# A change to a kernel

A Trainium2 kernel in raw Bass. Each change is traced through the code before it is run; then its result is given, and at the end why.

## The inputs

The reference program's inputs, by name, type and shape:

~~~text
x: float32 [12500, 256]
src: int32 [212500]
dst: int32 [212500]
edge_weight: float32 [212500]
L0_ffn_gamma: float32 [256]
L0_ffn_beta: float32 [256]
L0_ffn_Wr: float32 [256, 8]
L0_ffn_br: float32 [8]
L0_ffn_W1: float32 [8, 256, 512]
L0_ffn_b1: float32 [8, 512]
L0_ffn_W2: float32 [8, 512, 256]
L0_ffn_b2: float32 [8, 256]
~~~

## The kernel

This version passes the check below. Parts that the changes do not touch are left out, as marked.

~~~python
import numpy as np
import concourse.bass as bass
from concourse import mybir
from contextlib import ExitStack
F32 = mybir.dt.float32
F32R = mybir.dt.float32r
BF16 = mybir.dt.bfloat16
I32 = mybir.dt.int32
U32 = mybir.dt.uint32
ALU = mybir.AluOpType
ACT = mybir.ActivationFunctionType
AX = mybir.AxisListType
P = 128
N, D = 12500, 256
NEDGE = 212500
E, H = 8, 512
EPS = 1e-5
KD, KH = D // P, H // P
EROWS, ECOLS = 125, NEDGE // 125
EBLK = -(-ECOLS // P)
ELAST = ECOLS - (EBLK - 1) * P
PICK = 8
ROUNDS = -(-EBLK * EROWS // PICK)
G = 7
TILES = -(-N // P)
GROUPS = TILES // G
PARTS = ((0, 4), (4, G))
LAST = N - (TILES - 1) * P
CAP = (TILES + 1) * P
NT = 204
SPARE = NT - 2 * N // P
SLOTS = E * CAP + SPARE * P
META = 4
ROW = D + META
OUT_ROWS = N + P
ZB = 4
def wait_from(engine, sem, value):
    if not isinstance(value, int) or value > 0:
        engine.wait_ge(sem, value)
def used(g, s):
    return G * g + max(s - 1, 0)
def wait_apart(engine, sem, value, apart):
    engine.wait_ge(sem, value)
    engine.sem_inc(apart, 1)
X_STEPS = 26
STATS_STEPS = 26
ROUTE_STEPS = 16
PLACE_STEPS = 10
class Steps:
    def __init__(self, engine, sem, start):
        self.engine, self.sem, self.start, self.n = engine, sem, start, 0
    def did(self, ins):
        ins.then_inc(self.sem, 1)
        self.n += 1
    def wait(self, apart=None):
        self.engine.wait_ge(self.sem, self.start + self.n)
        if apart is not None:
            self.engine.sem_inc(apart, 1)
    def then(self, ins):
        self.did(ins)
        self.wait()
def build(nc, x, src, dst, edge_weight, gamma, beta, Wr, br, W1, b1, W2, b2, out):
    ctx = ExitStack()
    with ctx:
        def sb(name, shape, dt):
            return ctx.enter_context(nc.sbuf_tensor(name, shape, dt))
        def sem(name):
            return ctx.enter_context(nc.semaphore(name))
        slots = nc.dram_tensor("slots", [SLOTS, ROW], F32, kind="Internal").ap()
        w1h = sb("w1h", [P, E, KD, H], F32R)
        w1l = sb("w1l", [P, E, KD, H], F32R)
        w2h = sb("w2h", [P, E, KH, D], F32R)
        w2l = sb("w2l", [P, E, KH, D], F32R)
        b1p = sb("b1p", [P, H], BF16)
        b2p = sb("b2p", [P, D], BF16)
        pick_e = sb("pick_e", [P, E, P], BF16)
        XG = G * D
        arena_x = sb("arena_x", [P, 3 * XG], F32)
        xg = [arena_x[:, b * XG:(b + 1) * XG].rearrange("p (s d) -> p s d", s=G) for b in range(2)]
        xn = arena_x[:, 2 * XG:3 * XG].rearrange("p (s d) -> p s d", s=G)
        stage = [arena_x[:, i * H:(i + 1) * H] for i in range(2)]
        scaled = [arena_x[:, 2 * H:3 * H], arena_x[:, 2 * XG + 4 * D:2 * XG + 4 * D + H]]
        betb = arena_x[:, 3 * H:3 * H + KD * P].rearrange("p (k m) -> p k m", k=KD)
        table_id = arena_x[:, XG:XG + KD * D].rearrange("p (k d) -> p k d", k=KD)
        newer = arena_x[:, XG + KD * D:XG + 2 * KD * D].bitcast(I32).rearrange("p (k d) -> p k d", k=KD)
        hot_s = [arena_x[:, XG + (4 + i) * D:XG + (5 + i) * D] for i in range(2)]
        later = [arena_x[:, XG + 6 * D + i * P:XG + 6 * D + (i + 1) * P] for i in range(2)]
        hot_d = [arena_x[:, 2 * XG + 2 * i * D:2 * XG + 2 * (i + 1) * D].rearrange("p (a d) -> p a d", a=2) for i in range(2)]
        arena_z = sb("arena_z", [P, 2 * G * ROW], F32)
        ECT = EBLK * EROWS
        keyT = arena_z[:, 0:ECT]
        diag_key = arena_z[:, ECT:ECT + PICK * P].rearrange("p (j n) -> p j n", j=PICK)
        zg = [arena_z[:, b * G * ROW:(b + 1) * G * ROW].rearrange("p (s d) -> p s d", s=G) for b in range(2)]
        arena_s = sb("arena_s", [P, 2 * ECT], F32)
        score = arena_s[:, 0:ECT]
        junk = arena_s[:, ECT:2 * ECT]
        edge_no = junk.bitcast(I32)
        raw = [arena_x[0:EROWS, 0:ECOLS], arena_x[0:EROWS, ECOLS:2 * ECOLS]]
# ... lines 99 to 103 left out
        bpart = arena_s[0:E, 9 * D:9 * D + 3 * (H + D) // 2].bitcast(BF16).rearrange("e (q n) -> e q n", q=3)
# ... lines 105 to 107 left out
        EO = 4 * D + ZB * ROW
# ... lines 109 to 114 left out
        before = sb("before", [P, P], BF16)
# ... lines 116 to 120 left out
        gam = sb("gam", [P, KD], F32)
# ... lines 122 to 126 left out
        bet_e = sb("bet_e", [P, KD, E, E], F32)
        b1row = sb("b1row", [E, H], F32)
        b2row = sb("b2row", [E, D], F32)
# ... lines 130 to 184 left out
        psum = ctx.enter_context(nc.psum_tensor("psum", [P, 8, 512], F32))
        bank = [psum[:, i, :] for i in range(8)]
# ... lines 187 to 189 left out
        pool_passed = sem("pool_passed")
# ... lines 191 to 201 left out
        diag_ready = sem("diag_ready")
        rows_ready = sem("rows_ready")
        hot_ready = sem("hot_ready")
        new_ready = sem("new_ready")
        merged = sem("merged")
        table_ready = sem("table_ready")
        stage_in = [sem(f"stage_in{i}") for i in range(2)]
        w_high = sem("w_high")
        w_scaled = sem("w_scaled")
        w_low = sem("w_low")
        w_read = sem("w_read")
        b_zeroed = sem("b_zeroed")
        bias_mm = sem("bias_mm")
        bias_step = sem("bias_step")
        bias_split = sem("bias_split")
        bias_in = sem("bias_in")
        lbias_mm = sem("lbias_mm")
        lbias_ready = sem("lbias_ready")
        wrg_ready = sem("wrg_ready")
        scratch_ready = sem("scratch_ready")
        x_in = [[sem(f"x_in{i}_{h}") for h in range(2)] for i in range(2)]
        x1_out = [sem(f"x1_out{h}") for h in range(2)]
# ... lines 224 to 246 left out
        tables_ready = sem("tables_ready")
# ... lines 248 to 266 left out
        def _(sp):
# ... lines 268 to 270 left out
            with nc.allow_non_contiguous_dma(reason="two values a partition"):
                sp.dma_start(gam[:, :], gamma.rearrange("(k p) -> p k", p=P)).then_inc(small_in, 16)
                sp.dma_start(bet[:, :], beta.rearrange("(k p) -> p k", p=P)).then_inc(small_in, 16)
            sp.dma_start(brb[:, :], br.rearrange("(a e) -> a e", a=1).to_broadcast([P, E])).then_inc(small_in, 16)
            sp.dma_start(b1row[:, :], b1).then_inc(small_in, 16)
            sp.dma_start(b2row[:, :], b2).then_inc(small_in, 16)
            sp.wait_ge(block_turned, EBLK)
            def load_w1(e):
                for k in range(KD):
                    wait_from(sp, w_read, 2 * e - 1 + k)
                    wait_from(sp, w_high, 4 * e - 2 + 2 * k)
                    sp.dma_start(stage[k], W1[bass.ds(e, 1), k * P:(k + 1) * P, :].rearrange("a p h -> p (a h)")).then_inc(stage_in[k], 16)
            load_w1(0)
            with sp.Fori(1, E) as e:
                load_w1(e)
            with sp.Fori(0, E) as e:
                for k in range(2):
                    if k == 0:
                        sp.wait_ge(w_read, 2 * E)
                        sp.wait_ge(w_high, 4 * E)
                    sp.wait_ge(w_low, 2 * e + 2 * E - 1 + k)
                    sp.dma_start(stage[k].rearrange("p (k d) -> p k d", k=2),
                                 W2[bass.ds(e, 1), 2 * k * P:2 * (k + 1) * P, :].rearrange("a (k p) d -> p (a k) d", p=P)).then_inc(stage_in[k], 16)
            def load_x(g, b, h, full=True):
                lo, hi = PARTS[h]
                if full or h == 0:
                    sp.dma_start(xg[b][:, lo:hi, :], x_tiled[:, bass.ds(g * G + lo, hi - lo), :]).then_inc(x_in[b][h], 16)
                else:
                    sp.dma_start(xg[b][:, lo:hi - 1, :], x_tiled[:, g * G + lo:g * G + hi - 1, :]).then_inc(x_in[b][h], 16)
                    sp.dma_start(xg[b][0:LAST, G - 1, :], x[(TILES - 1) * P:N, :]).then_inc(x_in[b][h], 16)
            def turn_over(g, b, load=True, full=True):
                for h, (lo, hi) in enumerate(PARTS):
                    sp.wait_ge(g_added, G * g + hi)
                    sp.dma_start(out_tiled[:, bass.ds(g * G + lo, hi - lo), :], x1g[:, lo:hi, :]).then_inc(x1_out[h], 16)
                    if load:
                        load_x(g + 2, b, h, full)
            sp.wait_ge(w_low, 4 * E)
            for h in range(2):
                load_x(0, 0, h)
            sp.wait_ge(table_ready, 1)
            for h in range(2):
                load_x(1, 1, h)
            sp.wait_ge(bias_split, 1)
            sp.wait_ge(b_zeroed, 1)
            for q in range(3):
                sp.dma_start(b1p[q * E:(q + 1) * E, :], bpart[:, q, 0:H]).then_inc(bias_in, 16)
                sp.dma_start(b2p[q * E:(q + 1) * E, :], bpart[:, q, H:H + D]).then_inc(bias_in, 16)
            with sp.Fori(0, GROUPS // 2 - 2) as i:
                for u in range(2):
                    turn_over(2 * i + u, u)
            turn_over(GROUPS - 4, 0)
            turn_over(GROUPS - 3, 1, full=False)
            turn_over(GROUPS - 2, 0, load=False)
            lo, hi = PARTS[1]
            sp.wait_ge(g_added, G * GROUPS)
            sp.dma_start(out_tiled[:, (GROUPS - 1) * G:(GROUPS - 1) * G + lo, :], x1g[:, 0:lo, :]).then_inc(x1_out[0], 16)
            sp.dma_start(out_tiled[:, (GROUPS - 1) * G + lo:TILES - 1, :], x1g[:, lo:G - 1, :]).then_inc(x1_out[1], 16)
            sp.dma_start(out[(TILES - 1) * P:N, :], x1g[0:LAST, G - 1, :]).then_inc(x1_out[1], 16)
            sp.wait_ge(s_const, 4)
            sp.dma_start(out[N:OUT_ROWS, :], filler[:, 0:D]).then_inc(filled, 16)
            sp.dma_start(slots[E * CAP:SLOTS, :].rearrange("(n p) d -> p n d", p=P),
                         filler[:, :].unsqueeze(1).to_broadcast([P, SPARE, ROW])).then_inc(filled, 16)
            sp.wait_ge(tables_ready, 1)
            for e in range(E):
                r = sp.value_load(tail_i[0:1, e:e + 1], min_val=0, max_val=E * CAP)
                sp.dma_start(slots[bass.ds(r, P), :], filler[:, :]).then_inc(filled, 16)
            sp.wait_ge(filled, 16 * (E + 2))
            for b in range(2):
                sp.wait_ge(sent[b], 16 * 2 * G * GROUPS // 2)
            def load_z(i, u):
                r = sp.value_load(tile_i[0:1, 1, bass.ds(4 * i + u, 1)], min_val=0, max_val=SLOTS - P)
                sp.dma_start(zin[u % ZB][:, :], slots[bass.ds(r, P), :]).then_inc(z_in[u % ZB], 16)
            sp.wait_ge(bias_in, 6 * 16)
            for u in range(ZB):
                load_z(0, u)
# ... lines 346 to 351 left out
        def _(pool):
# ... lines 353 to 357 left out
            pool.memset(pick_e[:, :, :], 0.0)
            pool.memset(before[:, :], 1.0).then_inc(s_const, 1)
            pool.wait_ge(s_const, 3)
            pool.affine_select(out=ident[:, :], in_=ident[:, :], compare_op=ALU.not_equal, fill=1.0,
# ... lines 362 to 367 left out
            pool.memset(b2p[:, :], 0.0)
            pool.memset(b1p[:, :], 0.0).then_inc(b_zeroed, 1)
            for q in range(3):
                pool.affine_select(out=pick_e[:, :, :], in_=pick_e[:, :, :], compare_op=ALU.not_equal, fill=1.0,
# ... lines 372 to 379 left out
            pool.iota(iota_d[:, :], pattern=[[1, D]], base=0, channel_multiplier=0, allow_small_or_imprecise_dtypes=True)
            pool.iota(iota_e[:, :], pattern=[[1, E]], base=0, channel_multiplier=0, allow_small_or_imprecise_dtypes=True)
            pool.iota(first_e[:, :], pattern=[[-1, E]], base=E, channel_multiplier=0, allow_small_or_imprecise_dtypes=True)
            pool.iota(base_e[:, :], pattern=[[CAP, E]], base=0, channel_multiplier=0, allow_small_or_imprecise_dtypes=True)
            pool.iota(rowok[:, :], pattern=[[0, 1]], base=0, channel_multiplier=1, allow_small_or_imprecise_dtypes=True)
            pool.iota(tok[:, :], pattern=[[P, G]], base=0, channel_multiplier=1, allow_small_or_imprecise_dtypes=True).then_inc(s_const, 1)
            def low(c, target, full, high):
                wait_apart(pool, w_high, c, pool_passed)
                pool.tensor_tensor(target, full, high, ALU.subtract).then_inc(w_low, 1)
            pool.wait_ge(block_turned, EBLK)
            pool.memset(table_id[:, :, :], 0.0).then_inc(scratch_ready, 1)
            def fetch(r):
                wait_apart(pool, wanted_ready, r + 1, pool_passed)
                for j in range(PICK):
                    pool.indirect_dma_start(pw[:, j:j + 1], None, edge_weight.rearrange("(n a) -> n a", a=1),
                                            bass.IndirectOffsetOnAxis(ap=wanted[:, j:j + 1], axis=0)).then_inc(weights_in, 16)
            fetch(0)
            with pool.Fori(0, E) as e:
                for k in range(KD):
                    low(4 * e + 2 * k + 2, w1l[:, bass.ds(e, 1), k, :].rearrange("p a h -> p (a h)"), scaled[k],
                        w1h[:, bass.ds(e, 1), k, :].rearrange("p a h -> p (a h)").bitcast(F32))
            with pool.Fori(0, E) as e:
                for k in range(2):
                    low(4 * E + 2 * e + k + 1, w2l[:, bass.ds(e, 1), 2 * k:2 * k + 2, :].rearrange("p a k d -> p (a k d)"), stage[k],
                        w2h[:, bass.ds(e, 1), 2 * k:2 * k + 2, :].rearrange("p a k d -> p (a k d)").bitcast(F32))
            pool.wait_ge(n_max_ready, 1)
            most = pool.value_load(n_max[0:1, 0:1], min_val=0, max_val=ECT)
            with pool.If(most > PICK):
                with pool.Fori(1, ROUNDS) as r:
                    with pool.If(most > PICK * r):
                        fetch(r)
            def send(g, b, full=True):
                wait_apart(pool, routed, g + 1, pool_passed)
                for s in range(G):
                    n = P if full or s < G - 1 else LAST
                    for k in range(2):
                        pool.indirect_dma_start(slots[:, :], bass.IndirectOffsetOnAxis(ap=pos[b][0:n, k, s:s + 1], axis=0),
                                                zg[b][0:n, s, :], None).then_inc(sent[b], 16)
# ... lines 418 to 422 left out
            def scatter_add(i, u):
                wait_apart(pool, y_ready[u], i + 1, pool_passed)
                if isinstance(i, int):
                    wait_from(pool, y_out[1 - u], 16 * (i + u))
                else:
                    wait_apart(pool, y_out[1 - u], 16 * (i + u), pool_passed)
                pool.indirect_dma_start(out[:, :], bass.IndirectOffsetOnAxis(ap=yid[u][:, 0:1], axis=0),
                                        ysb[u][:, :], None, compute_op=ALU.add).then_inc(y_out[u], 16)
            for h in range(2):
                pool.wait_ge(x1_out[h], 16 * (GROUPS + h))
            pool.wait_ge(filled, 16 * (E + 2))
            for u in range(2):
# ... lines 435 to 441 left out
        def _(pe):
            def wide(b, n):
                return bank[b][:, 0:n]
# ... lines 445 to 451 left out
            pe.wait_ge(n_edge_ready, 1)
            nc.tensor.transpose(bank[5][0:1, 0:P], n_edge[:, :], ident[:, :]).then_inc(n_edge_turned, 1)
            pe.wait_ge(wrg_ready, 1)
            for k in range(KD):
                last = nc.tensor.matmul(bank[6][:, 0:E], betb[:, k, :], wr[:, k, :], start=(k == 0), stop=(k == KD - 1))
            last.then_inc(lbias_mm, 1)
            for e in range(E):
                for k in range(KD):
                    pe.wait_ge(stage_in[k], 16 * e + 16)
                    nc.tensor.matmul(bank[7][0:E, :], bet_e[:, k, e, :], stage[k], start=(e + k == 0),
                                     stop=(e == E - 1 and k == KD - 1)).then_inc(w_read, 1)
            pe.wait_ge(n_max_ready, 1)
            most = pe.value_load(n_max[0:1, 0:1], min_val=0, max_val=ECT)
            def picks(r):
                pe.wait_ge(diag_ready, r + 1)
                for q in range(2):
                    nc.tensor.matmul(bank[q], ones[:, :], diag_key[:, 4 * q:4 * q + 4, :].rearrange("p j n -> p (j n)"), start=True, stop=True)
                    last = nc.tensor.matmul(bank[2 + q], ones[:, :], diag_no[:, 4 * q:4 * q + 4, :].rearrange("p j n -> p (j n)"), start=True, stop=True)
                last.then_inc(rows_ready, 1)
                for j in range(PICK):
                    pe.wait_ge(hot_ready, PICK * r + j + 1)
                    for m in range(KD):
                        last = nc.tensor.matmul(bank[4 * (1 - j % 2) + m], hot_s[j % 2][:, m * P:(m + 1) * P],
                                                hot_d[j % 2].rearrange("p a n -> p (a n)"), start=True, stop=True)
                    last.then_inc(new_ready, 1)
            picks(0)
            with pe.If(most > PICK):
                with pe.Fori(1, ROUNDS) as r:
                    with pe.If(most > PICK * r):
                        picks(r)
            def turn_x(g, s):
                c = G * g + s
                pe.wait_ge(xn_ready, c + 1)
                for k in range(KD):
                    last = nc.tensor.transpose(bank[s % 2][:, k * P:(k + 1) * P], xn[:, s, k * P:(k + 1) * P], ident[:, :])
                last.then_inc(xT_mm, 1)
            def edge_product(g, s):
                c = G * g + s
                pe.wait_ge(xT_ready, c + 1)
                wait_from(pe, g_added, used(g, s))
                for k in range(KD):
                    last = nc.tensor.matmul(bank[2 + s % 2][:, 0:D], xT[s % 2][:, k * P:(k + 1) * P], table[:, k, :],
                                            start=(k == 0), stop=(k == KD - 1))
                last.then_inc(g_ready, 1)
            def turn_z(g, s, b):
                pe.wait_ge(z_ready, G * g + s + 1)
                for k in range(KD):
                    last = nc.tensor.transpose(bank[4 + s % 2][:, k * P:(k + 1) * P], zg[b][:, s, k * P:(k + 1) * P], ident[:, :])
                last.then_inc(zT_mm, 1)
            def logits(g, s):
                pe.wait_ge(zT_ready, G * g + s + 1)
                for k in range(KD):
                    last = nc.tensor.matmul(bank[6][:, s * E:(s + 1) * E], zT[s % 2][:, k * P:(k + 1) * P], wrg[:, k, :],
                                            start=(k == 0), stop=(k == KD - 1))
                last.then_inc(logits_ready, 1)
            def ranks(g):
                pe.wait_ge(chosen_ready, g + 1)
                o = bank[7][:, 0:G * E].rearrange("p (e s) -> p e s", e=E)
                nc.tensor.matmul(o, before[:, :], chosen[:, :, 1:G + 1], start=True, stop=False)
                nc.tensor.matmul(o, onesb[:, :], earlier[:, :, 0:G],
                                 start=False, stop=True).then_inc(rank_ready, 1)
            def group(g, b, x_side=True, z_side=True, older=True):
                if x_side:
                    turn_x(g, 0)
                    turn_x(g, 1)
                    edge_product(g, 0)
                    turn_x(g, 2)
                    edge_product(g, 1)
                    turn_x(g, 3)
                if older:
                    ranks(g - 2)
                if z_side:
                    turn_z(g - 1, 0, 1 - b)
                    turn_z(g - 1, 1, 1 - b)
                    logits(g - 1, 0)
                for s in range(2, G):
                    if z_side:
                        turn_z(g - 1, s, 1 - b)
                    if x_side:
                        edge_product(g, s)
                        if s + 2 < G:
                            turn_x(g, s + 2)
                    if z_side:
                        logits(g - 1, s - 1)
                if z_side:
                    logits(g - 1, G - 1)
            pe.wait_ge(table_ready, 1)
            pe.wait_ge(lbias_ready, 1)
            pe.wait_ge(bias_split, 1)
            group(0, 0, z_side=False, older=False)
            group(1, 1, older=False)
            with pe.Fori(1, GROUPS // 2) as i:
                for u in range(2):
                    group(2 * i + u, u)
            group(GROUPS, 0, x_side=False)
            ranks(GROUPS - 1)
            pe.wait_ge(routed, GROUPS)
            nc.tensor.matmul(bank[6][:, 0:E], onesb[:, :], earlier[:, :, G], start=True, stop=True).then_inc(count_mm, 1)
            pe.wait_ge(tables_ready, 1)
            pe.wait_ge(w_low, 4 * E)
            pe.wait_ge(bias_in, 6 * 16)
            def turn_z(i, u):
                pe.wait_ge(z_in[u % ZB], 16 * (i + u // ZB) + 16)
                wait_from(pe, xl_ready, 4 * i + u - 1)
                for k in range(KD):
                    last = nc.tensor.transpose(bank[u % 2][:, k * P:(k + 1) * P], zin[u % ZB][:, k * P:(k + 1) * P], ident[:, :])
                last.then_inc(zx_mm, 1)
            def up(i, u):
                j, b = 4 * i + u, u % 2
# ... lines 561 to 565 left out
                for k in range(KD):
                    for xs, ws in ((xh, w1h), (xh, w1l), (xl, w1h)):
                        last = nc.tensor.matmul(o, xs[b][:, k * P:(k + 1) * P], ws[:, bass.ds(e, 1), k, :].rearrange("p a h -> p (a h)"),
                                                start=False, stop=(k == KD - 1 and xs is xl))
                last.then_inc(h_mm, 1)
            def turn_h(i, u):
                j, b = 4 * i + u, u % 2
                pe.wait_ge(h_ready, j + 1)
                wait_from(pe, hl_ready, j - 1)
                for k in range(KH):
                    last = nc.tensor.transpose(bank[4 + b][:, k * P:(k + 1) * P], hact[:, k * P:(k + 1) * P], ident[:, :])
                last.then_inc(hT_mm, 1)
            def down(i, u):
                j, b = 4 * i + u, u % 2
# ... lines 580 to 584 left out
                for k in range(KH):
                    for hs, ws in ((hh, w2h), (hh, w2l), (hl, w2h)):
                        last = nc.tensor.matmul(o, hs[:, k * P:(k + 1) * P], ws[:, bass.ds(e, 1), k, :].rearrange("p a h -> p (a h)"),
                                                start=False, stop=(k == KH - 1 and hs is hl))
                last.then_inc(y_mm, 1)
            def tile_step(i, u):
                turn_z(i, u + 2)
                up(i, u + 1)
                down(i, u)
                turn_h(i, u + 1)
# ... lines 595 to 611 left out
        def _(dve):
# ... lines 613 to 640 left out
            def over_columns(a):
                return a.unsqueeze(2).to_broadcast([P, PICK, P])
# ... lines 643 to 675 left out
                def hot(j):
                    v.tensor_scalar(hot_s[j % 2], iota_d[:, :], psf[:, j:j + 1], alive[:, j:j + 1], ALU.is_equal, ALU.mult)
                    v.tensor_scalar(hot_d[j % 2][:, 0, :], iota_d[:, :], pdf[:, j:j + 1], pw[:, j:j + 1], ALU.is_equal, ALU.mult)
                    v.tensor_scalar(hot_d[j % 2][:, 1, :], iota_d[:, :], pdf[:, j:j + 1], top[:, j:j + 1], ALU.is_equal, ALU.mult).then_inc(hot_ready, 1)
# ... lines 680 to 693 left out
            with dve.If(most > PICK):
                with dve.Fori(1, ROUNDS) as r:
                    with dve.If(most > PICK * r):
                        pick_round(r, edge_before + per_round * r)
            v.memset(gap[:, :], 0.0).then_inc(table_ready, 1)
            v.tensor_tensor(lbias[:, :], bank[6][:, 0:E], brb[:, :], ALU.add).then_inc(lbias_ready, 1)
            t = Steps(dve, bias_step, 0)
            dve.wait_ge(w_read, 2 * E)
            t.then(v.tensor_tensor(b1row[:, :], bank[7][0:E, :], b1row[:, :], ALU.add))
            for q in range(3):
                t.did(v.tensor_copy(bpart[:, q, 0:H], b1row[:, :]))
                last = v.tensor_copy(bpart[:, q, H:H + D], b2row[:, :])
                if q < 2:
                    t.then(last)
                    t.did(v.tensor_tensor(b1row[:, :], b1row[:, :], bpart[:, q, 0:H], ALU.subtract))
                    t.then(v.tensor_tensor(b2row[:, :], b2row[:, :], bpart[:, q, H:H + D], ALU.subtract))
            last.then_inc(bias_split, 1)
            def over_tiles(a):
                return a.unsqueeze(1).to_broadcast([P, G, E])
            def over_experts(a):
                return a.unsqueeze(2).to_broadcast([P, G, E])
            def rsqrt(t, a):
                u, w, r = var_u[:, a, :], rs_a[:, a, :], rs[:, a, :]
# ... lines 717 to 722 left out
                for _ in range(3):
# ... lines 724 to 731 left out
                    yield
            def shifts(a, ready):
                v.scalar_tensor_tensor(out=shift[:, a, :], in0=mv[:, a, :, 0], scalar=-1.0, in1=rs[:, a, :], op0=ALU.mult, op1=ALU.mult).then_inc(ready, 1)
            def x_scales(g, b, loads=1):
                t = Steps(dve, x_step, X_STEPS * g)
                for s in range(G):
                    for h, (lo, hi) in enumerate(PARTS):
                        if s == lo:
                            dve.wait_ge(x_in[b][h], 8 * (g - b) + 16 * (loads if h == 1 else 1))
                    t.did(v.bn_stats(bn6[:, 1, s, :], xg[b][:, s, :]))
                    yield
                t.wait(apart=dve_passed)
                for s in range(G):
                    t.did(v.bn_aggr(mv[:, 1, s, :], bn6[:, 1, s, :]))
                    yield
                t.wait()
                t.did(v.tensor_scalar(var_u[:, 1, :], mv[:, 1, :, 1], 1.0, EPS, ALU.mult, ALU.add))
                yield
                for _ in rsqrt(t, 1):
                    yield
                t.wait()
                shifts(1, x_scale_ready)
                assert t.n == X_STEPS, t.n
# ... lines 755 to 824 left out
            def group(g, b, first=False, last=False, loads=1):
                t = Steps(dve, stats_step, STATS_STEPS * g)
                scales = iter(()) if last else x_scales(g + 1, 1 - b, loads)
                router = iter(()) if first else route(g - 1, 1 - b)
                places = iter(()) if first or (isinstance(g, int) and g < 2) else place(g - 2, b)
                def fill(steps):
                    next(steps, None)
                for _ in places:
                    fill(scales)
                for s in range(G):
                    fill(scales)
                    if not first:
                        for h, (lo, hi) in enumerate(PARTS):
                            if s == lo:
                                dve.wait_ge(x1_out[h], 16 * g)
                        dve.wait_ge(z_ready, G * (g - 1) + s + 1)
                    dve.wait_ge(g_ready, G * g + s + 1)
                    v.tensor_tensor(x1g[:, s, :], bank[2 + s % 2][:, 0:D], xg[b][:, s, :], ALU.add).then_inc(g_added, 1)
                    fill(scales)
                    fill(scales)
                    if s > 0:
                        dve.wait_ge(g_added, G * g + s)
                        t.did(v.bn_stats(bn6[:, 0, s - 1, :], x1g[:, s - 1, :]))
                        fill(scales)
                dve.wait_ge(g_added, G * g + G)
                fill(scales)
                t.did(v.bn_stats(bn6[:, 0, G - 1, :], x1g[:, G - 1, :]))
                fill(scales)
                t.wait(apart=dve_passed)
                for s in range(G):
                    t.did(v.bn_aggr(mv[:, 0, s, :], bn6[:, 0, s, :]))
                fill(scales)
                fill(router)
                t.wait()
                t.did(v.tensor_scalar(var_u[:, 0, :], mv[:, 0, :, 1], 1.0 + EPS, EPS * EPS, ALU.mult, ALU.add))
                fill(scales)
                fill(router)
                for _ in rsqrt(t, 0):
                    fill(scales)
                    fill(router)
                t.wait()
                shifts(0, z_scale_ready)
                for _ in scales:
                    pass
                for _ in router:
                    pass
                assert t.n == STATS_STEPS, t.n
            dve.wait_ge(bias_in, 6 * 16)
            for _ in x_scales(0, 0):
                pass
            group(0, 0, first=True)
            group(1, 1)
            with dve.Fori(1, GROUPS // 2 - 1) as i:
                for u in range(2):
# ... lines 879 to 897 left out
            for e in range(E):
                t.did(v.scalar_tensor_tensor(out=tile_e[:, :], in0=iota_d[:, 0:NT], scalar=ends[:, e:e + 1], in1=tile_e[:, :], op0=ALU.is_ge, op1=ALU.add))
                t.then(v.tensor_scalar(tmp_t[:, :], iota_d[:, 0:NT], ends[:, e:e + 1], jump[:, e:e + 1], ALU.is_ge, ALU.mult))
                t.then(v.tensor_tensor(tile_row[:, :], tile_row[:, :], tmp_t[:, :], ALU.add))
            v.tensor_scalar(tile_i[:, 0, :], tile_e[0:1, :], float(E - 1), None, ALU.min)
            v.tensor_copy(tile_i[:, 1, :], tile_row[0:1, :]).then_inc(tables_ready, 1)
            def meta(i, u):
                j, b = 4 * i + u, u % 2
                z = zin[u % ZB]
                dve.wait_ge(z_in[u % ZB], 16 * (i + u // ZB) + 16)
                wait_from(dve, y_ready[b], 2 * i + u // 2)
                wait_from(dve, y_out[b], 32 * i + 16 * (u // 2))
                v.tensor_scalar(second[b][:, :], z[:, D + 1:D + 2], tile_e[:, bass.ds(j, 1)], None, ALU.not_equal).then_inc(meta_step, 1)
                dve.wait_ge(meta_step, j + 1)
                v.tensor_copy(yid[b][:, :], z[:, D:D + 1])
                v.scalar_tensor_tensor(out=ywt[b][:, :], in0=second[b][:, :], scalar=z[:, D + 3:D + 4], in1=z[:, D + 2:D + 3],
                                       op0=ALU.mult, op1=ALU.add).then_inc(meta_ready, 1)
            def x_low(i, u):
                b = u % 2
                dve.wait_ge(xh_ready, 4 * i + u + 1)
                v.tensor_tensor(xl[b][:, :], bank[b][:, 0:D], xh[b][:, :].bitcast(F32), ALU.subtract).then_inc(xl_ready, 1)
            def h_low(i, u):
                dve.wait_ge(hh_ready, 4 * i + u + 1)
                v.tensor_tensor(hl[:, :], bank[4 + u % 2][:, :], hh[:, :].bitcast(F32), ALU.subtract).then_inc(hl_ready, 1)
            def tile_step(i, u):
                x_low(i, u + 2)
                meta(i, u + 1)
                h_low(i, u + 1)
# ... lines 926 to 940 left out
        def _(act):
            def copy(out_, in_):
                return nc.scalar.activation(out_, in_, ACT.Copy)
            act.wait_ge(s_const, 4)
            tv = keyT.rearrange("p (b r) -> p b r", b=EBLK)
            for q in range(4):
                hi = min(4 * q + 4, EBLK)
                act.wait_ge(block_turned, hi)
                full = hi - 4 * q - (1 if q == 3 else 0)
                bv = bank[q].rearrange("p (b r) -> p b r", b=4)
                ins = copy(tv[:, 4 * q:4 * q + full, :], bv[:, 0:full, 0:EROWS])
                if q == 3:
                    ins = copy(tv[0:ELAST, EBLK - 1, :], bv[0:ELAST, full, 0:EROWS])
                ins.then_inc(block_out, 1)
            act.wait_ge(small_in, 96)
            def high1(e):
                for k in range(KD):
                    act.wait_ge(stage_in[k], 16 * e + 16)
                    nc.scalar.activation(w1h[:, bass.ds(e, 1), k, :].rearrange("p a h -> p (a h)"), stage[k], ACT.Copy,
                                         scale=gam[:, k:k + 1]).then_inc(w_high, 1)
                    wait_from(act, w_low, 2 * e - 1 + k)
                    nc.scalar.activation(scaled[k], stage[k], ACT.Copy, scale=gam[:, k:k + 1]).then_inc(w_high, 1)
            high1(0)
            with act.Fori(1, E) as e:
                high1(e)
            with act.Fori(0, E) as e:
                for k in range(2):
                    act.wait_ge(stage_in[k], 16 * e + 16 * E + 16)
                    copy(w2h[:, bass.ds(e, 1), 2 * k:2 * k + 2, :].rearrange("p a k d -> p (a k d)"), stage[k]).then_inc(w_high, 1)
            def x_norm(g, s, b):
                wait_from(act, xT_mm, G * (g - 1) + s + 1)
                nc.scalar.activation(xn[:, s, :], xg[b][:, s, :], ACT.Identity, scale=rs[:, 1, s:s + 1],
                                     bias=shift[:, 1, s:s + 1]).then_inc(xn_ready, 1)
            def z_norm(g, s, b):
                nc.scalar.activation(zg[b][:, s, 0:D], x1g[:, s, :], ACT.Identity, scale=rs[:, 0, s:s + 1],
                                     bias=shift[:, 0, s:s + 1]).then_inc(z_ready, 1)
            def x_copy(g, s):
                act.wait_ge(xT_mm, G * g + s + 1)
                wait_from(act, g_ready, used(g, s))
                copy(xT[s % 2], bank[s % 2][:, 0:D]).then_inc(xT_ready, 1)
            def z_copy(g, s):
                act.wait_ge(zT_mm, G * g + s + 1)
                wait_from(act, logits_ready, used(g, s))
                copy(zT[s % 2], bank[4 + s % 2][:, 0:D]).then_inc(zT_ready, 1)
            def group(g, b, x_side=True, z_side=True, older=True):
                if x_side:
                    act.wait_ge(x_scale_ready, g + 1)
                    x_norm(g, 0, b)
                    x_norm(g, 1, b)
                    x_copy(g, 0)
                    x_norm(g, 2, b)
                    x_copy(g, 1)
                    for s in range(3, G):
                        x_norm(g, s, b)
                if older:
                    exp_gap(g - 2)
                if z_side:
                    act.wait_ge(z_scale_ready, g)
                    wait_from(act, sent[1 - b], 16 * G * (g - 1 - (1 - b)))
                    z_norm(g - 1, 0, 1 - b)
                    z_norm(g - 1, 1, 1 - b)
                if z_side:
                    z_copy(g - 1, 0)
                    z_norm(g - 1, 2, 1 - b)
                    z_copy(g - 1, 1)
                    z_norm(g - 1, 3, 1 - b)
                if x_side:
                    x_copy(g, 2)
                    x_copy(g, 3)
                for s in range(2, G):
                    if z_side:
                        if s + 2 < G:
                            z_norm(g - 1, s + 2, 1 - b)
                        z_copy(g - 1, s)
                    if x_side and s + 2 < G:
                        x_copy(g, s + 2)
            def exp_gap(g):
                act.wait_ge(gap_ready, g + 1)
                nc.scalar.activation(egap[:, :], gap[:, :], ACT.Exp).then_inc(egap_ready, 1)
# ... lines 1020 to 1028 left out
            def x_high(i, u):
                j, b = 4 * i + u, u % 2
                act.wait_ge(zx_mm, j + 1)
                wait_from(act, h_mm, j - 1)
                copy(xh[b][:, :], bank[b][:, 0:D]).then_inc(xh_ready, 1)
            def gelu(i, u):
                j, b = 4 * i + u, u % 2
                act.wait_ge(h_mm, j + 1)
                wait_from(act, hT_mm, j)
                nc.scalar.activation(hact[:, :], bank[2 + b][:, :], ACT.Gelu).then_inc(h_ready, 1)
            def h_high(i, u):
                j, b = 4 * i + u, u % 2
                act.wait_ge(hT_mm, j + 1)
                wait_from(act, y_mm, j)
                copy(hh[:, :], bank[4 + b][:, :]).then_inc(hh_ready, 1)
            def y_scale(i, u):
                j, b = 4 * i + u, u % 2
                act.wait_ge(y_mm, j + 1)
                act.wait_ge(meta_ready, j + 1)
                wait_from(act, y_out[b], 32 * i + 16 * (u // 2))
                nc.scalar.activation(ysb[b][:, :], bank[6 + b][:, 0:D], ACT.Copy, scale=ywt[b][:, :]).then_inc(y_ready[b], 1)
            def tile_step(i, u):
                x_high(i, u + 2)
                gelu(i, u + 1)
                y_scale(i, u)
                h_high(i, u + 1)
# ... lines 1055 to 1070 left out
_INS = ['x', 'src', 'dst', 'edge_weight', 'L0_ffn_gamma', 'L0_ffn_beta', 'L0_ffn_Wr', 'L0_ffn_br', 'L0_ffn_W1', 'L0_ffn_b1',
        'L0_ffn_W2', 'L0_ffn_b2']
def kernel(**inputs):
# ... lines 1074 to 1077 left out
    for name in _INS:
        a = np.ascontiguousarray(inputs[name])
        arrays[f"in_{name}_dram"] = a
        args.append(nc.dram_tensor(f"in_{name}_dram", a.shape, mybir.dt.from_np(a.dtype), kind="ExternalInput").ap())
    args.append(nc.dram_tensor("out_0_dram", (OUT_ROWS, D), F32, kind="ExternalOutput").ap())
# ... lines 1083 to 1086 left out
~~~

## The check

Each version is built for the chip and then run in the instruction-level simulator with its race detector on. The run must end, and the outputs must be finite and agree with the reference within bounds. A version can fail by a data race, a semaphore race, a deadlock, NaN or inf, wrong values, a read of memory that it has not written, or a refusal by the build. The simulator fills memory that was never written with NaN and refuses most reads of bytes that still belong to an earlier tile.

## Change 1, to the kernel above

~~~diff
--- before.py
+++ after.py
@@ -19,6 +19,7 @@
 EROWS, ECOLS = 125, NEDGE // 125
 EBLK = -(-ECOLS // P)
 ELAST = ECOLS - (EBLK - 1) * P
+EARLY = 5
 PICK = 8
 ROUNDS = -(-EBLK * EROWS // PICK)
 G = 7
@@ -33,6 +34,8 @@
 META = 4
 ROW = D + META
 OUT_ROWS = N + P
+SB = 4
+PIECES = E * KD
 ZB = 4
 def wait_from(engine, sem, value):
     if not isinstance(value, int) or value > 0:
@@ -78,7 +81,6 @@
         arena_x = sb("arena_x", [P, 3 * XG], F32)
         xg = [arena_x[:, b * XG:(b + 1) * XG].rearrange("p (s d) -> p s d", s=G) for b in range(2)]
         xn = arena_x[:, 2 * XG:3 * XG].rearrange("p (s d) -> p s d", s=G)
-        stage = [arena_x[:, i * H:(i + 1) * H] for i in range(2)]
         scaled = [arena_x[:, 2 * H:3 * H], arena_x[:, 2 * XG + 4 * D:2 * XG + 4 * D + H]]
         betb = arena_x[:, 3 * H:3 * H + KD * P].rearrange("p (k m) -> p k m", k=KD)
         table_id = arena_x[:, XG:XG + KD * D].rearrange("p (k d) -> p k d", k=KD)
@@ -89,6 +91,8 @@
         arena_z = sb("arena_z", [P, 2 * G * ROW], F32)
         ECT = EBLK * EROWS
         keyT = arena_z[:, 0:ECT]
+        stage_more = sb("stage_more", [P, H], F32)
+        stage = [arena_x[:, 0:H], arena_x[:, H:2 * H], arena_z[:, ECT + PICK * P:ECT + PICK * P + H], stage_more[:, :]]
         diag_key = arena_z[:, ECT:ECT + PICK * P].rearrange("p (j n) -> p j n", j=PICK)
         zg = [arena_z[:, b * G * ROW:(b + 1) * G * ROW].rearrange("p (s d) -> p s d", s=G) for b in range(2)]
         arena_s = sb("arena_s", [P, 2 * ECT], F32)
@@ -205,13 +209,15 @@
         new_ready = sem("new_ready")
         merged = sem("merged")
         table_ready = sem("table_ready")
-        stage_in = [sem(f"stage_in{i}") for i in range(2)]
+        stage_in = [sem(f"stage_in{i}") for i in range(SB)]
         w_high = sem("w_high")
+        w_product = sem("w_product")
         w_scaled = sem("w_scaled")
         w_low = sem("w_low")
         w_read = sem("w_read")
         b_zeroed = sem("b_zeroed")
         bias_mm = sem("bias_mm")
+        bias_added = sem("bias_added")
         bias_step = sem("bias_step")
         bias_split = sem("bias_split")
         bias_in = sem("bias_in")
@@ -275,22 +281,29 @@
             sp.dma_start(b1row[:, :], b1).then_inc(small_in, 16)
             sp.dma_start(b2row[:, :], b2).then_inc(small_in, 16)
             sp.wait_ge(block_turned, EBLK)
-            def load_w1(e):
-                for k in range(KD):
-                    wait_from(sp, w_read, 2 * e - 1 + k)
-                    wait_from(sp, w_high, 4 * e - 2 + 2 * k)
-                    sp.dma_start(stage[k], W1[bass.ds(e, 1), k * P:(k + 1) * P, :].rearrange("a p h -> p (a h)")).then_inc(stage_in[k], 16)
-            load_w1(0)
-            with sp.Fori(1, E) as e:
-                load_w1(e)
-            with sp.Fori(0, E) as e:
-                for k in range(2):
-                    if k == 0:
-                        sp.wait_ge(w_read, 2 * E)
-                        sp.wait_ge(w_high, 4 * E)
-                    sp.wait_ge(w_low, 2 * e + 2 * E - 1 + k)
-                    sp.dma_start(stage[k].rearrange("p (k d) -> p k d", k=2),
-                                 W2[bass.ds(e, 1), 2 * k * P:2 * (k + 1) * P, :].rearrange("a (k p) d -> p (a k) d", p=P)).then_inc(stage_in[k], 16)
+            w1_pieces = W1.rearrange("(i u) (k p) h -> i u k p h", u=2, p=P)
+            w2_pieces = W2.rearrange("(i u) (k p) d -> i u k p d", u=2, p=P)
+            def load_w1(i, b):
+                before = SB * i + b + 1 - SB
+                wait_from(sp, w_read, before)
+                wait_from(sp, w_product, before)
+                sp.dma_start(stage[b], w1_pieces[bass.ds(i, 1), b // 2, b % 2, :, :].rearrange("a p h -> p (a h)")).then_inc(stage_in[b], 16)
+            for b in range(SB):
+                load_w1(0, b)
+            with sp.Fori(1, E // 2) as i:
+                for b in range(SB):
+                    load_w1(i, b)
+            def load_w2(i, b):
+                sp.dma_start(stage[b].rearrange("p (k d) -> p k d", k=2),
+                             w2_pieces[bass.ds(i, 1), b // 2, 2 * (b % 2):2 * (b % 2) + 2, :, :].rearrange("a k p d -> p (a k) d")).then_inc(stage_in[b], 16)
+            for b in range(SB):
+                sp.wait_ge(w_read, PIECES - SB + b + 1)
+                sp.wait_ge(w_product, PIECES - SB + b + 1)
+                load_w2(0, b)
+            with sp.Fori(1, E // 2) as i:
+                for b in range(SB):
+                    sp.wait_ge(w_low, PIECES + SB * (i - 1) + b + 1)
+                    load_w2(i, b)
             def load_x(g, b, h, full=True):
                 lo, hi = PARTS[h]
                 if full or h == 0:
@@ -304,17 +317,12 @@
                     sp.dma_start(out_tiled[:, bass.ds(g * G + lo, hi - lo), :], x1g[:, lo:hi, :]).then_inc(x1_out[h], 16)
                     if load:
                         load_x(g + 2, b, h, full)
-            sp.wait_ge(w_low, 4 * E)
+            sp.wait_ge(w_low, 2 * PIECES)
             for h in range(2):
                 load_x(0, 0, h)
             sp.wait_ge(table_ready, 1)
             for h in range(2):
                 load_x(1, 1, h)
-            sp.wait_ge(bias_split, 1)
-            sp.wait_ge(b_zeroed, 1)
-            for q in range(3):
-                sp.dma_start(b1p[q * E:(q + 1) * E, :], bpart[:, q, 0:H]).then_inc(bias_in, 16)
-                sp.dma_start(b2p[q * E:(q + 1) * E, :], bpart[:, q, H:H + D]).then_inc(bias_in, 16)
             with sp.Fori(0, GROUPS // 2 - 2) as i:
                 for u in range(2):
                     turn_over(2 * i + u, u)
@@ -334,6 +342,11 @@
             for e in range(E):
                 r = sp.value_load(tail_i[0:1, e:e + 1], min_val=0, max_val=E * CAP)
                 sp.dma_start(slots[bass.ds(r, P), :], filler[:, :]).then_inc(filled, 16)
+            sp.wait_ge(bias_split, 1)
+            sp.wait_ge(b_zeroed, 1)
+            for q in range(3):
+                sp.dma_start(b1p[q * E:(q + 1) * E, :], bpart[:, q, 0:H]).then_inc(bias_in, 16)
+                sp.dma_start(b2p[q * E:(q + 1) * E, :], bpart[:, q, H:H + D]).then_inc(bias_in, 16)
             sp.wait_ge(filled, 16 * (E + 2))
             for b in range(2):
                 sp.wait_ge(sent[b], 16 * 2 * G * GROUPS // 2)
@@ -383,8 +396,8 @@
             pool.iota(base_e[:, :], pattern=[[CAP, E]], base=0, channel_multiplier=0, allow_small_or_imprecise_dtypes=True)
             pool.iota(rowok[:, :], pattern=[[0, 1]], base=0, channel_multiplier=1, allow_small_or_imprecise_dtypes=True)
             pool.iota(tok[:, :], pattern=[[P, G]], base=0, channel_multiplier=1, allow_small_or_imprecise_dtypes=True).then_inc(s_const, 1)
-            def low(c, target, full, high):
-                wait_apart(pool, w_high, c, pool_passed)
+            def low(ready, c, target, full, high):
+                wait_apart(pool, ready, c, pool_passed)
                 pool.tensor_tensor(target, full, high, ALU.subtract).then_inc(w_low, 1)
             pool.wait_ge(block_turned, EBLK)
             pool.memset(table_id[:, :, :], 0.0).then_inc(scratch_ready, 1)
@@ -396,11 +409,13 @@
             fetch(0)
             with pool.Fori(0, E) as e:
                 for k in range(KD):
-                    low(4 * e + 2 * k + 2, w1l[:, bass.ds(e, 1), k, :].rearrange("p a h -> p (a h)"), scaled[k],
+                    wait_apart(pool, w_high, 2 * e + k + 1, pool_passed)
+                    low(w_product, 2 * e + k + 1, w1l[:, bass.ds(e, 1), k, :].rearrange("p a h -> p (a h)"), scaled[k],
                         w1h[:, bass.ds(e, 1), k, :].rearrange("p a h -> p (a h)").bitcast(F32))
-            with pool.Fori(0, E) as e:
-                for k in range(2):
-                    low(4 * E + 2 * e + k + 1, w2l[:, bass.ds(e, 1), 2 * k:2 * k + 2, :].rearrange("p a k d -> p (a k d)"), stage[k],
+            with pool.Fori(0, E // 2) as i:
+                for b in range(SB):
+                    e, k = 2 * i + b // 2, b % 2
+                    low(w_high, PIECES + SB * i + b + 1, w2l[:, bass.ds(e, 1), 2 * k:2 * k + 2, :].rearrange("p a k d -> p (a k d)"), stage[b],
                         w2h[:, bass.ds(e, 1), 2 * k:2 * k + 2, :].rearrange("p a k d -> p (a k d)").bitcast(F32))
             pool.wait_ge(n_max_ready, 1)
             most = pool.value_load(n_max[0:1, 0:1], min_val=0, max_val=ECT)
@@ -455,26 +470,30 @@
             for k in range(KD):
                 last = nc.tensor.matmul(bank[6][:, 0:E], betb[:, k, :], wr[:, k, :], start=(k == 0), stop=(k == KD - 1))
             last.then_inc(lbias_mm, 1)
-            for e in range(E):
+            def bias_product(e):
                 for k in range(KD):
-                    pe.wait_ge(stage_in[k], 16 * e + 16)
-                    nc.tensor.matmul(bank[7][0:E, :], bet_e[:, k, e, :], stage[k], start=(e + k == 0),
-                                     stop=(e == E - 1 and k == KD - 1)).then_inc(w_read, 1)
+                    n = KD * e + k
+                    pe.wait_ge(stage_in[n % SB], 16 * (n // SB) + 16)
+                    nc.tensor.matmul(bank[7][0:E, :], bet_e[:, k, e, :], stage[n % SB], start=(n == 0), stop=(n == PIECES - 1)).then_inc(w_read, 1)
+            for e in range(EARLY):
+                bias_product(e)
             pe.wait_ge(n_max_ready, 1)
             most = pe.value_load(n_max[0:1, 0:1], min_val=0, max_val=ECT)
-            def picks(r):
+            def picks(r, late=()):
                 pe.wait_ge(diag_ready, r + 1)
                 for q in range(2):
                     nc.tensor.matmul(bank[q], ones[:, :], diag_key[:, 4 * q:4 * q + 4, :].rearrange("p j n -> p (j n)"), start=True, stop=True)
                     last = nc.tensor.matmul(bank[2 + q], ones[:, :], diag_no[:, 4 * q:4 * q + 4, :].rearrange("p j n -> p (j n)"), start=True, stop=True)
                 last.then_inc(rows_ready, 1)
                 for j in range(PICK):
+                    if j % 2 == 0 and j // 2 < len(late):
+                        bias_product(late[j // 2])
                     pe.wait_ge(hot_ready, PICK * r + j + 1)
                     for m in range(KD):
                         last = nc.tensor.matmul(bank[4 * (1 - j % 2) + m], hot_s[j % 2][:, m * P:(m + 1) * P],
                                                 hot_d[j % 2].rearrange("p a n -> p (a n)"), start=True, stop=True)
                     last.then_inc(new_ready, 1)
-            picks(0)
+            picks(0, late=range(EARLY, E))
             with pe.If(most > PICK):
                 with pe.Fori(1, ROUNDS) as r:
                     with pe.If(most > PICK * r):
@@ -537,7 +556,6 @@
                     logits(g - 1, G - 1)
             pe.wait_ge(table_ready, 1)
             pe.wait_ge(lbias_ready, 1)
-            pe.wait_ge(bias_split, 1)
             group(0, 0, z_side=False, older=False)
             group(1, 1, older=False)
             with pe.Fori(1, GROUPS // 2) as i:
@@ -548,7 +566,7 @@
             pe.wait_ge(routed, GROUPS)
             nc.tensor.matmul(bank[6][:, 0:E], onesb[:, :], earlier[:, :, G], start=True, stop=True).then_inc(count_mm, 1)
             pe.wait_ge(tables_ready, 1)
-            pe.wait_ge(w_low, 4 * E)
+            pe.wait_ge(w_low, 2 * PIECES)
             pe.wait_ge(bias_in, 6 * 16)
             def turn_z(i, u):
                 pe.wait_ge(z_in[u % ZB], 16 * (i + u // ZB) + 16)
@@ -697,17 +715,8 @@
                         pick_round(r, edge_before + per_round * r)
             v.memset(gap[:, :], 0.0).then_inc(table_ready, 1)
             v.tensor_tensor(lbias[:, :], bank[6][:, 0:E], brb[:, :], ALU.add).then_inc(lbias_ready, 1)
-            t = Steps(dve, bias_step, 0)
-            dve.wait_ge(w_read, 2 * E)
-            t.then(v.tensor_tensor(b1row[:, :], bank[7][0:E, :], b1row[:, :], ALU.add))
-            for q in range(3):
-                t.did(v.tensor_copy(bpart[:, q, 0:H], b1row[:, :]))
-                last = v.tensor_copy(bpart[:, q, H:H + D], b2row[:, :])
-                if q < 2:
-                    t.then(last)
-                    t.did(v.tensor_tensor(b1row[:, :], b1row[:, :], bpart[:, q, 0:H], ALU.subtract))
-                    t.then(v.tensor_tensor(b2row[:, :], b2row[:, :], bpart[:, q, H:H + D], ALU.subtract))
-            last.then_inc(bias_split, 1)
+            dve.wait_ge(w_read, PIECES)
+            v.tensor_tensor(b1row[:, :], bank[7][0:E, :], b1row[:, :], ALU.add).then_inc(bias_added, 1)
             def over_tiles(a):
                 return a.unsqueeze(1).to_broadcast([P, G, E])
             def over_experts(a):
@@ -869,7 +878,6 @@
                 for _ in router:
                     pass
                 assert t.n == STATS_STEPS, t.n
-            dve.wait_ge(bias_in, 6 * 16)
             for _ in x_scales(0, 0):
                 pass
             group(0, 0, first=True)
@@ -901,6 +909,19 @@
                 t.then(v.tensor_tensor(tile_row[:, :], tile_row[:, :], tmp_t[:, :], ALU.add))
             v.tensor_scalar(tile_i[:, 0, :], tile_e[0:1, :], float(E - 1), None, ALU.min)
             v.tensor_copy(tile_i[:, 1, :], tile_row[0:1, :]).then_inc(tables_ready, 1)
+            t = Steps(dve, bias_step, 0)
+            dve.wait_ge(bias_added, 1)
+            dve.wait_ge(tables_ready, 1)
+            for h in range(2):
+                dve.wait_ge(x1_out[h], 16 * (GROUPS + h))
+            for q in range(3):
+                t.did(v.tensor_copy(bpart[:, q, 0:H], b1row[:, :]))
+                last = v.tensor_copy(bpart[:, q, H:H + D], b2row[:, :])
+                if q < 2:
+                    t.then(last)
+                    t.did(v.tensor_tensor(b1row[:, :], b1row[:, :], bpart[:, q, 0:H], ALU.subtract))
+                    t.then(v.tensor_tensor(b2row[:, :], b2row[:, :], bpart[:, q, H:H + D], ALU.subtract))
+            last.then_inc(bias_split, 1)
             def meta(i, u):
                 j, b = 4 * i + u, u % 2
                 z = zin[u % ZB]
@@ -953,20 +974,23 @@
                     ins = copy(tv[0:ELAST, EBLK - 1, :], bv[0:ELAST, full, 0:EROWS])
                 ins.then_inc(block_out, 1)
             act.wait_ge(small_in, 96)
-            def high1(e):
-                for k in range(KD):
-                    act.wait_ge(stage_in[k], 16 * e + 16)
-                    nc.scalar.activation(w1h[:, bass.ds(e, 1), k, :].rearrange("p a h -> p (a h)"), stage[k], ACT.Copy,
-                                         scale=gam[:, k:k + 1]).then_inc(w_high, 1)
-                    wait_from(act, w_low, 2 * e - 1 + k)
-                    nc.scalar.activation(scaled[k], stage[k], ACT.Copy, scale=gam[:, k:k + 1]).then_inc(w_high, 1)
-            high1(0)
-            with act.Fori(1, E) as e:
-                high1(e)
-            with act.Fori(0, E) as e:
-                for k in range(2):
-                    act.wait_ge(stage_in[k], 16 * e + 16 * E + 16)
-                    copy(w2h[:, bass.ds(e, 1), 2 * k:2 * k + 2, :].rearrange("p a k d -> p (a k d)"), stage[k]).then_inc(w_high, 1)
+            def high1(i, b):
+                e, k = 2 * i + b // 2, b % 2
+                act.wait_ge(stage_in[b], 16 * i + 16)
+                nc.scalar.activation(w1h[:, bass.ds(e, 1), k, :].rearrange("p a h -> p (a h)"), stage[b], ACT.Copy,
+                                     scale=gam[:, k:k + 1]).then_inc(w_high, 1)
+                wait_from(act, w_low, SB * i + b - 1)
+                nc.scalar.activation(scaled[k], stage[b], ACT.Copy, scale=gam[:, k:k + 1]).then_inc(w_product, 1)
+            for b in range(SB):
+                high1(0, b)
+            with act.Fori(1, E // 2) as i:
+                for b in range(SB):
+                    high1(i, b)
+            with act.Fori(0, E // 2) as i:
+                for b in range(SB):
+                    e, k = 2 * i + b // 2, b % 2
+                    act.wait_ge(stage_in[b], 16 * i + 16 * (PIECES // SB) + 16)
+                    copy(w2h[:, bass.ds(e, 1), 2 * k:2 * k + 2, :].rearrange("p a k d -> p (a k d)"), stage[b]).then_inc(w_high, 1)
             def x_norm(g, s, b):
                 wait_from(act, xT_mm, G * (g - 1) + s + 1)
                 nc.scalar.activation(xn[:, s, :], xg[b][:, s, :], ACT.Identity, scale=rs[:, 1, s:s + 1],
~~~

### Trace

1. Hunks, in order.
- Constants `EARLY = 5`, `SB = 4`, `PIECES = E * KD` = 16.
- `stage` grows from two slots to four: two in `arena_x`, one in `arena_z`, one new `stage_more` (2 KiB per partition).
- Semaphores: `stage_in` has four members; `w_product` and `bias_added` are new.
- SP: W1 and W2 loads become loops over four slots; the `bpart` DMAs move after the tail fills; the x wait becomes `2 * PIECES`.
- Pool: `low` takes a semaphore; W1 lows wait on `w_high` and `w_product`.
- PE: five experts' bias products precede the picks, three fall inside `picks(0)`; `bias_split` wait removed.
- DVE: the bias split moves after `tables_ready`; the `bias_in` wait before `x_scales(0, 0)` goes.
- ACT: `high1(i, b)` increments `w_high` once and `w_product` once.

2. Slot addresses. ECOLS = 1700, EBLK = 14, so ECT = 1750. `diag_key` is columns 1750 to 2774 of `arena_z`; `stage[2]` is 2774 to 3286, and the arena has 2·7·260 = 3640 columns. `keyT` and `diag_key` are disjoint from it. In `arena_x`, slots 0 and 1 take 0 to 1024, `scaled[0]` 1024 to 1536, `betb` up to 1792, `scaled[1]` 4608 to 5120. No printed view in use at that time overlaps. Lines 99-103 and 109-114 are left out, so further views there cannot be checked.

3. Can `zg[1]` (1820 to 3640) be written while `stage[2]` is live? Its printed writer `z_norm` follows x data. `load_x(0, 0, h)` waits `w_low >= 32`, which is 16 W1 lows plus 16 W2 lows. The last reader of a W2 slot is `low`, which itself waited on ACT's `w_high`. Every x-phase write therefore lies behind it through `x_in`. The W2 loads waited for `w_read`, so PE's stage reads are behind it as well.

4. W1 slot reuse. Piece n = 4i+b. SP waits `before` = n−3 on both semaphores: pieces 0 to 3 have −3 to 0 and skip; piece 4 needs 1 and 1; piece 15 needs 12. Slot 0 is read for piece 0 by PE (`w_read` 1) and by two ACT activations, of which the second increments `w_product`. ACT is strict FIFO in the Trainium skill's queue account, so both reads are behind it. Each slot has only one load in flight, on its own semaphore, which is the DMA page's condition for trusting a multiple of 16.

5. W2 reuse. `load_w2(0, b)` waits 13+b on both semaphores, the counts for pieces 12 to 15. For i = 1, b = 0 it waits `w_low >= 17`, the low of W2 piece 0; for i = 3, b = 3 it waits 28, piece 11 in the same slot. ACT waits `16 * i + 64 + 16`: four W1 loads per slot, then the W2 one. Both sides agree.

6. Pool and `scaled`. Product n writes `scaled[n % 2]` after `w_low >= n-1`, meaning low n−2 is done. Low n waits `w_high >= n+1` and `w_product >= n+1`; `w_high` now counts one per W1 piece, then 17 to 32 for W2. `low(w_high, PIECES + SB * i + b + 1, ...)` starts at 17 and ends at 32. Indices e = 2i + b//2, k = b%2 match the rearranged DRAM slices `[ds(i,1), b // 2, ...]`.

7. Could the early bias products deadlock with Pool's `fetch(0)`? Without lows, products stop at two, so loads stop after piece 5; PE wants pieces 0 to 9 before the picks. Pool's lows follow `fetch(0)`, which waits `wanted_ready >= 1`. If that needed PE's `picks(0)`, PE would be stuck. pick_round is partly left out. In the original, piece 4's load needs `w_high >= 6`, which takes `scaled[0]` of piece 2, needing `w_low >= 1`, and PE consumed all 16 pieces before the picks. That order completes only if `wanted_ready` does not need `picks(0)`, so the cycle is absent here too.

8. Late products. `late` is 5, 6, 7; j = 0, 2, 4 run them, with n = 10 to 15, and `stop` at 15. Their pieces depend on SP, ACT and Pool, and Pool is past `fetch(0)` by then, with the later `n_max_ready` wait only after all lows. DVE waiting for `new_ready` meanwhile holds none of those three. No cycle closes.

9. Does the bank 7 accumulation survive the interleaving? `picks` writes banks 0 to 3, then 4, 5 or 0, 1. The PSUM page clears bits only in the written bank, so the open group in bank 7 keeps its sum. DVE's reads of rows fall in other banks, so no printed access collides with it.

10. The removed `bias_split` wait on PE. The next bank 7 writer is `ranks(0)` in group 2, behind `chosen_ready >= 1`, an increment that belongs to group 0's routing on DVE (route is partly left out). DVE's read of bank 7 precedes all of that on a strict FIFO queue, and a semaphore-waiting chain such as `t.wait` lies between. Bank 6 keeps its own `lbias_ready` wait. The read is over before the write.

11. The moved split. `bpart` is columns 2304 to 3456 of `arena_s`, on E partitions. The old `bias_in` wait shows that this range is reused in the group phase. Before writing it now, DVE waits `bias_added`, `tables_ready`, `x1_out[0] >= 224` and `x1_out[1] >= 240`. SP issues 14 stores on half 0 and 15 on half 1, so the totals are exactly met. PE and ACT readers of the group phase are behind the last logits and `count_mm`, hence behind the tables. `b1row` is read after `bias_added`.

12. After the split, can expert buffers overwrite `bpart` before its DMAs read it? SP's `load_z` follows `bias_in >= 96`, all six DMAs; ACT and DVE expert writes follow `z_in` or PE transposes. `b1p` is zeroed behind `b_zeroed`, and PE waits `bias_in` before the expert matmuls. Whether `tile_e` aliases `bpart` lies in unprinted allocations.

13. Does SP's new order block? It passes `tables_ready` and the fills, then waits `bias_split`; DVE reaches that after stores SP issued earlier. Nothing later on SP is needed first.

14. Legality and space. The new operands are SBUF fp32 as before; `before` in `load_w1` is local and leaves the tensor used in `ranks` alone. The build grows by 2 KiB; the total cannot be formed from printed lines.

15. Weighing: no fault stands. The riskiest new access is the DVE write of `bpart` in `arena_s` late in the kernel, closed by `dve.wait_ge(x1_out[h], 16 * (GROUPS + h))` together with `tables_ready` before it and SP's `bias_in` wait after. Remaining doubt is an unprinted alias of `stage[2]` or `bpart`, or space. The forecast is that the version passes.

Verdict before the run: it passes the check (chance of passing: 80 in 100).

### Result

The version passed the check.

## Why change 1 passed

A near version failed with a data race:

~~~text
RaceCondition: Single-core race (core 0)
WRITE(arena_s) without proper synchronization with prior op READ(arena_s) that updates x1_out1 to 224, but this WRITE only waited on x1_out1 >= 208. The prior op is SDMA packets on HWDGE queue of SP (qSPDynamicHW) engines 0,1,2,3,4,5,6,7,8,9,10,11,12,13,14,15 (#96 on engine 0).
Prior Instruction I-267 :  SP DMACopy out=[dt.float32@out_0_dram_set+3112960:[[256, 128], [32768, 2], [1, 256]]] in=[dt.float32@arena_s_set+2048:[[3500, 128], [256, 2], [1, 256]]] queue=qSPDynamicHW mode=Copy oob_is_err=True cce_op=AluOpType.bypass single_packet=False ant_dge_precooked=True  update:S[x1_out1]+=16
[cut]
~~~

From that version to this one:

~~~diff
--- before.py
+++ after.py
@@ -913,4 +913,6 @@
             dve.wait_ge(bias_added, 1)
             dve.wait_ge(tables_ready, 1)
+            for h in range(2):
+                dve.wait_ge(x1_out[h], 16 * (GROUPS + h))
             for q in range(3):
                 t.did(v.tensor_copy(bpart[:, q, 0:H], b1row[:, :]))
~~~

The weakest place is the late split into `bpart`. It lies in `arena_s` from column `9 * D` = 2304 to 3456, on E partitions. The near version's message shows what else is there. The flagged store reads two slots of 256 from offset 2048 and writes `out` from element 3112960, which is row 12160, tile 95. This is the last group's `x1g[:, lo:G - 1, :]`, slots 4 and 5 in columns 2048 to 2560. The message does not name the write; likely it is the first `v.tensor_copy(bpart[:, q, 0:H], b1row[:, :])`, whose 512 bf16 values fill columns 2304 to 2560, slot 5.

Without the two added lines, DVE's strongest wait on these stores is `dve.wait_ge(x1_out[h], 16 * g)` with g = 13, the message's 208. The store raises `x1_out1` to 224. `tables_ready` does not cover it.

The line `dve.wait_ge(x1_out[h], 16 * (GROUPS + h))` asks for 224 and 240. Half 0 has 14 stores and half 1 has 15, because the last group splits its second half. Both totals are exact, so every store has finished reading.

The deciding rule is in the DMA page, and the message fits it: a completed semaphore count shows that a DMA is done, and a wait that stops short of it, here 208 of 224, does not.

The trace in hindsight. The forecast was right. Step 11 decided it: it gives `bpart` as 2304 to 3456 and the waits as 224 and 240, and the near version's failure shows that these waits carry the result. 

Step 11 inferred the reuse of the range from the old `bias_in` wait; the message now shows the overlap with `x1g`. Step 7 rested partly on the left-out `pick_round` and on the earlier version's completion. Step 8 leans on `pick_round`, and step 10 on the left-out `route`.

The pass settles, for the checker, the doubts about space, an alias of `stage[2]` or of `bpart`, and a cycle through `fetch(0)`. A run on a chip: not run.

To carry over. When late writes move into an arena that outgoing DMAs still read, compare the writer's last completed wait with the total of all stores on each semaphore, including a last group split into two DMAs.
